# A change to a kernel

A Trainium2 kernel in Tile. Each change is traced through the code before it is run; then its result is given, and at the end why.

## The inputs

The reference program's inputs, by name, type and shape:

~~~text
L0_attn_hidden_states: float32 [4, 256, 512]
L0_attn_Wq: float32 [4096, 512]
L0_attn_Wk: float32 [1024, 512]
L0_attn_Wv: float32 [1024, 512]
L0_attn_Wo: float32 [512, 4096]
L0_attn_Wg: float32 [4096, 512]
L0_attn_Win: float32 [32, 512]
L0_attn_dt_bias: float32 [32]
L0_attn_A_log_bias: float32 [32]
L0_attn_gnorm_w: float32 [128]
L0_ffn_router_weight: float32 [64, 512]
L0_ffn_router_bias: float32 [64]
L0_ffn_expert_bias: float32 [64, 512]
L1_attn_in_proj_w: float32 [18560, 512]
L1_attn_conv_w: float32 [10240, 1, 4]
L1_attn_conv_b: float32 [10240]
L1_attn_dt_bias: float32 [128]
L1_attn_A_log: float32 [128]
L1_attn_D: float32 [128]
L1_attn_norm_w: float32 [8192]
L1_attn_out_proj_w: float32 [512, 8192]
L1_ffn_A: float32 [64, 16, 512]
L1_ffn_B: float32 [64, 512, 16]
L1_ffn_Wr: float32 [64, 512]
~~~

## The kernel

This version passes the check below. Parts that the changes do not touch are left out, as marked.

~~~python
from contextlib import ExitStack
from itertools import islice
import numpy as np
import concourse.bass as bass
import concourse.tile as tile
from concourse import mybir
from concourse.masks import make_identity
from concourse._compat import with_exitstack
F32 = mybir.dt.float32
F32R = mybir.dt.float32r
AF = mybir.ActivationFunctionType
ALU = mybir.AluOpType
AX = mybir.AxisListType
PSUM = bass.MemoryType.PSUM
P = 128
NB, SEQ, HID = 4, 256, 512
NT = NB * SEQ // P
KC = HID // P
HT = NT // 2
FREE = HT * P
EPS = 1e-5
GONE = -30000.0
YB = 3
LONE1, FIRST3, LONE3 = 3, 1, 2
PUMP = 1
AHEAD = 0
BANK1, BANK3 = "o", "x"
LATE = (0, 3)
STEP1 = "K S0 W T S1 S2 W G0 G1 K C K P U A0 K W P A1 T P P Q0 N0 W W N1 Q1 T T W K D F".split()
SIDE1 = "S0 W G0 T P K C W W P P W S1 K G1 S2 U P A0 N0 A1 P Q0 T W T F W N1 K Q1 T T D W W".split()
STEP3 = "W T0 M0 B I0 W I1 T1 O0 G0 W W O1 W M1 W P O2 W W G1 P W O3 D0 D1 W W".split()
SIDE3 = "T0 I0 I1 M0 P B P P O0 W O1 G0 T1 G1 W W P M1 O2 O3 W P W P D0 D1 E E".split()
def mid(ap, n):
    return ap.unsqueeze(1).to_broadcast([ap.shape[0], n, ap.shape[1]])
def last(ap, n):
    return ap.unsqueeze(2).to_broadcast([ap.shape[0], ap.shape[1], n])
class Ctx:
    pass
def constants(k, tc, pool):
    nc = tc.nc
    k.ident = pool.tile([P, P], F32, name="ident")
    make_identity(nc, k.ident)
    k.upper = pool.tile([P, P], F32, name="upper")
    nc.gpsimd.memset(k.upper, 1.0)
    nc.gpsimd.affine_select(
        out=k.upper, in_=k.upper, compare_op=ALU.is_ge, fill=0.0, base=0,
        pattern=[[1, P]], channel_multiplier=-1,
    )
    k.lower = pool.tile([P, P], F32, name="lower")
    nc.gpsimd.memset(k.lower, 1.0)
    nc.gpsimd.affine_select(
        out=k.lower, in_=k.lower, compare_op=ALU.is_gt, fill=0.0, base=0,
        pattern=[[-1, P]], channel_multiplier=1,
    )
    k.ones = pool.tile([P, 1], F32, name="ones")
    nc.gpsimd.memset(k.ones, 1.0)
    k.mean = pool.tile([P, P], F32R, name="mean")
    nc.vector.tensor_scalar(k.mean, k.ident, 0.0, 1.0 / P, ALU.mult, ALU.add)
    k.eps = pool.tile([P, 1], F32, name="eps")
    nc.gpsimd.memset(k.eps, EPS)
    k.neghalf = pool.tile([P, 4], F32, name="neghalf")
    nc.gpsimd.memset(k.neghalf, -0.5)
def moments(k, tc, t, tag):
    nc = tc.nc
    stats = k.small([P, 6], f"stats_{tag}_{t}", "ln_stats")
    nc.vector.bn_stats(stats, k.x[t])
    mv = k.small([P, 2], f"mv_{tag}_{t}", "ln_mv", 6)
    nc.vector.bn_aggr(mv, stats)
    rstd = k.small([P, 1], f"rstd_{tag}_{t}", "ln_rstd", 6)
    nc.gpsimd.tensor_scalar_add(rstd, mv[:, 1:2], EPS)
    nc.gpsimd.tensor_tensor(rstd, rstd, k.neghalf[:, 0:1], ALU.pow)
    return mv[:, 0:1], rstd
def centre(k, tc, t, of, tag, into="xn"):
    bufs = 1 if into == "xn" else 2
    xn = k.wk.tile([P, HID], F32, tag=into, name=f"xn_{tag}_{t}", bufs=bufs)
    tc.nc.vector.tensor_scalar(xn, k.x[t], *of, ALU.subtract, ALU.mult)
    return xn
def turned(k, tc, xn, name):
    ps = k.psum.tile([P, KC, P], F32, tag=k.bank, name=f"ps_{name}")
    for c in range(KC):
        tc.nc.tensor.transpose(ps[:, c, :], xn[:, c * P:(c + 1) * P], k.ident)
    return ps
def normalize(k, tc, half, tag, into=("xn",)):
# ... lines 84 to 88 left out
    yield
    for at, t in enumerate(tiles):
        xn = xns[at]
        ps = turned(k, tc, xn, f"xn_{tag}_{t}")
        hi, lo = (part[:, :, at * P:at * P + P] for part in k.xs[half])
        nc.scalar.copy(hi, ps)
        nc.vector.tensor_tensor(lo, ps, hi.bitcast(F32), ALU.subtract)
        if at + ahead < HT:
            xns.append(centre(k, tc, tiles[at + ahead], of[at + ahead], tag, into[at % ahead]))
        yield
def split(k, tc, w, name, tag, scale=None, late=False):
    nc = tc.nc
    n = w.shape[1]
    bufs = 3 if tag == "w" else 2
    hi = k.wp.tile([P, 2, HID], F32R, tag=tag + "h", name=f"{name}_h", bufs=bufs)[:, 0:n, :]
    lo = k.wp.tile([P, 2, HID], F32R, tag=tag + "l", name=f"{name}_l", bufs=bufs)[:, 0:n, :]
    if scale is None:
        high = nc.scalar.copy(hi, w)
        if late:
            tc.keep_in_program_order(high)
        nc.gpsimd.tensor_tensor(lo, w, hi.bitcast(F32), ALU.subtract)
    else:
        for i in range(n):
            high = nc.scalar.activation(hi[:, i, :], w[:, i, :], AF.Copy, scale=scale[i])
            nc.vector.scalar_tensor_tensor(
                lo[:, i, :], w[:, i, :], scale[i], hi[:, i, :].bitcast(F32),
                ALU.mult, ALU.subtract,
            )
            if late:
                tc.keep_in_program_order(high)
    return hi, lo
class Weights:
    def __init__(self, k, tc):
        self.k, self.tc = k, tc
        self.all, self.at, self.due = [], 0, -1
    def add(self, src, name, tag, scale=None):
        n = len(self.all)
        one = Ctx()
        one.src, one.name, one.tag, one.scale, one.raw = src, name, tag, scale, None
        self.all.append(one)
        def parts():
            self.until(n)
            return one.parts
        parts.n = n
        return parts
    def load(self, n):
        if n < len(self.all) and self.all[n].raw is None:
            one = self.all[n]
            one.raw = self.k.wp.tile([P, 2, HID], F32, tag="raw", name=f"raw_{one.name}")
            self.tc.nc.sync.dma_start(one.raw, one.src)
    def until(self, n):
        while self.at <= n:
            one = self.all[self.at]
            self.load(self.at)
            one.parts = split(self.k, self.tc, one.raw, one.name, one.tag, one.scale, self.at in LATE)
            one.raw = one
            self.at += 1
            self.load(self.at)
            self.load(self.at + 1)
    def step(self):
        if self.at <= self.due:
            self.until(self.at)
def chunk(w, n):
    return [part[:, n, :].rearrange("p (c m) -> p c m", c=KC) for part in w]
def proj(k, tc, w, half, name, tag="x"):
    bufs = 1 if tag in "ty" else 2
    ps = k.psum.tile([P, FREE], F32, tag=tag, name=f"ps_{name}", bufs=bufs)
    x = k.xs[half]
    terms = [(w[0], x[0]), (w[0], x[1]), (w[1], x[0])]
    for c in range(KC):
        for n, (a, b) in enumerate(terms):
            tc.nc.tensor.matmul(
                ps, a[:, c, :], b[:, c, :], start=(c == 0 and n == 0), stop=(c == KC - 1 and n == 2)
            )
    return ps
def steps_of(k, tc, half, w, n, bias, amp, top, dt, start, cum, tag, spare, weigh=False, into="xn"):
    nc = tc.nc
    ps = proj(k, tc, w, half, f"dt{tag}_{half}", k.bank)
    room = k.wk.tile([P, FREE], F32, tag=into, name=f"room{tag}_{half}", bufs=1 if into == "xn" else 2)
    vT = room[0:n, :]
    nc.vector.tensor_scalar_add(vT, ps[0:n, :], bias)
    yield
    ps = k.psum.tile([P, HT, n], F32, tag=k.bank, name=f"ps_v{tag}_{half}")
# ... lines 172 to 175 left out
    spare = k.wk.tile([P, FREE], F32, tag=spare, name=f"e{tag}_{half}", bufs=4)
# ... lines 177 to 182 left out
    k.act(e, e, AF.Exp, scale=-1.0)
# ... lines 184 to 195 left out
    al = spare[:, 0:HT * n].rearrange("p (t h) -> p t h", t=HT)
    nc.vector.tensor_tensor(al, dt.rearrange("p b z h -> p (b z) h"), mid(amp, HT), ALU.mult)
    yield
    ps = k.psum.tile([n, HT, P], F32, tag=k.bank, name=f"ps_cum{tag}_{half}")
    for t in range(HT):
        nc.tensor.matmul(ps[:, t, :], al[:, t, :], k.upper, start=True, stop=True)
    cumT = room[0:n, :]
    nc.scalar.copy(cumT, ps.rearrange("h t l -> h (t l)"))
    for z in range(2):
        nc.sync.dma_start(
            cum[z].rearrange("h (b l) -> h b l", b=2),
            cumT.rearrange("h (b z l) -> h z b l", b=2, z=2)[:, z],
        )
    ps = k.psum.tile([P, 2, 2, n], F32, tag=k.bank, name=f"ps_in{tag}_{half}")
    nc.tensor.matmul(
        ps.rearrange("p b z h -> p (b z h)"), k.upper, spare[:, 0:HT * n],
        start=True, stop=True,
    )
    within = start[:, 0:2].rearrange("p z h b -> p b z h")
# ... lines 215 to 217 left out
    ps = k.psum.tile([P, 2, n], F32, tag=k.bank, name=f"ps_tail{tag}_{half}")
    nc.tensor.matmul(ps, k.lower, al[:, 0::2, :], start=True, stop=True)
    if weigh:
        nc.vector.tensor_scalar_max(e, dt, 1.2e-38)
        k.act(e, e, AF.Ln)
        nc.vector.tensor_tensor(across, ps, e[:, :, 0, :], ALU.add)
        nc.vector.tensor_tensor(within, within, e, ALU.add)
    else:
        nc.vector.tensor_copy(across, ps)
    yield
def exponents(k, tc, cum, start, name):
    nc = tc.nc
    gb = k.wk.tile([P, 2, 4, P], F32, tag="gb", name=f"gb_{name}")
    nc.sync.dma_start(
        gb.rearrange("p z q l -> p z (q l)"),
        cum.rearrange("z h f -> z (h f)").partition_broadcast(P),
    )
    m = k.wk.tile([P, 3, 4, P], F32, tag="m", name=f"m_{name}")
    for blk, engine in enumerate((nc.vector, nc.gpsimd, nc.gpsimd)):
        at = start[:, blk].rearrange("p h b -> p (h b)")
        engine.tensor_tensor(m[:, blk], gb[:, min(blk, 1)], last(at, P), ALU.add)
    causal = m[:, 0:2].rearrange("p z q l -> p (z q) l")
    nc.gpsimd.affine_select(
        out=causal, in_=causal, compare_op=ALU.is_ge, fill=GONE, base=0,
        pattern=[[0, 8], [1, P]], channel_multiplier=-1,
    )
    k.act(m, m, AF.Exp)
    return m
def retention(k, tc, io, arrive, begun, done, tail):
    nc = tc.nc
    NH, NG = 32, 8
    with ExitStack() as st:
        only = st.enter_context(tc.tile_pool(name="s1", bufs=2))
        dram = st.enter_context(tc.tile_pool(name="s1d", bufs=1, space=bass.MemoryType.DRAM))
# ... lines 252 to 254 left out
        at = 2 * SEQ
        start = room[:, at:at + 3 * n].rearrange("p (a k h b) -> p a k h b", a=2, k=3, h=NH)
        qs = k.wk.tile([P, 2, 2, FREE], F32R, tag="big", name="qs")
        cum = [dram.tile([2, NH, FREE // 2], F32, name=f"cum1_{half}") for half in range(2)]
        arrive(0)
        bias = k.small([NH, 1], "dtb1")
        nc.sync.dma_start(bias, io["L0_attn_dt_bias"])
        amp = k.small([P, NH], "amp1")
        nc.sync.dma_start(amp, io["L0_attn_A_log_bias"].partition_broadcast(P))
        win = k.wk.tile([P, KC, P], F32, tag="yh", name="win", bufs=YB)
        nc.gpsimd.memset(win, 0.0)
        nc.sync.dma_start(win[:, :, 0:NH], io["L0_attn_Win"])
        k.act(amp, amp, AF.Exp)
        nc.vector.tensor_scalar_mul(amp, amp, -1.0)
        wd = [k.wk.tile([P, KC, P], F32R, tag="yl", name=f"win_{part}", bufs=YB) for part in "hl"]
        nc.scalar.copy(wd[0], win)
        nc.vector.tensor_tensor(wd[1], win, wd[0].bitcast(F32), ALU.subtract)
        def steps(half):
            dt = k.small([P, 2, 2, NH], f"dt1_{half}", "lg", 1)
            yield from steps_of(
                k, tc, half, wd, NH, bias, amp, None, dt, start[:, half], cum[half], "1", "y", True,
                "gb",
            )
        def rope(ps, hi, lo, name):
            ps = ps.rearrange("p (b s) -> p b s", b=2)
            t1 = k.wk.tile([P, 2, SEQ], F32, tag="cv", name=f"r1_{name}")
            one = nc.vector.tensor_tensor(t1, ps, mid(cos, 2), ALU.mult)
            if name == "k_0_0":
                tc.keep_in_program_order(one)
            t2 = k.wk.tile([P, 2, SEQ], F32, tag="xd", name=f"r2_{name}")
            nc.vector.tensor_tensor(t2[0:64], ps[64:128], mid(sin[64:128], 2), ALU.mult)
            nc.vector.tensor_tensor(t2[64:128], ps[0:64], mid(sin[0:64], 2), ALU.mult)
            nc.gpsimd.tensor_tensor(t1, t1, t2, ALU.add)
            t1 = t1.rearrange("p b s -> p (b s)")
            nc.scalar.copy(hi, t1)
            nc.vector.tensor_tensor(lo, t1, hi.bitcast(F32), ALU.subtract)
        def keys(g, half, w):
            nm = f"{g}_{half}"
            kk = [k.wk.tile([P, FREE], F32R, tag="a", name=f"k{part}_{nm}", bufs=4) for part in "hl"]
            rope(proj(k, tc, chunk(w, 0), half, f"k_{nm}"), *kk, f"k_{nm}")
            yield
            vT = k.wk.tile([P, FREE], F32, tag="sq", name=f"vT_{nm}", bufs=1)
            nc.scalar.copy(vT, proj(k, tc, chunk(w, 1), half, f"v_{nm}"))
            ps = k.psum.tile([P, HT, P], F32, tag="x", name=f"ps_vt_{nm}")
            for t in range(HT):
                nc.tensor.transpose(ps[:, t, :], vT[:, t * P:t * P + P], k.ident)
            v = [
                k.wk.tile([P, HT, P], F32R, tag="sg", name=f"v{part}_{nm}", bufs=4)
                for part in "hl"
            ]
            nc.scalar.copy(v[0], ps)
            nc.vector.tensor_tensor(v[1], ps, v[0].bitcast(F32), ALU.subtract)
            kv[half] = kk, v
            yield
        def decays(u):
            hs = slice(u.h0, u.h0 + 2)
            u.m = exponents(k, tc, cum[u.half][:, hs, :], start[:, u.half, :, hs], f"1_{u.name}")
        def queries(u, w, h):
            nm = f"q_{u.name}_{h}"
            rope(proj(k, tc, chunk(w, h), u.half, nm), qs[:, 0, h, :], qs[:, 1, h, :], nm)
        def gates(u, w, h, bank="x"):
            nc.scalar.copy(
                u.sg[:, h, :], proj(k, tc, chunk(w, h), u.half, f"g1_{u.name}_{h}", bank)
            )
        def scores(u, blk, tag):
            kh, kl = u.kk
            zj, zi = ((0, 0), (1, 1), (0, 1))[blk]
            ps = k.psum.tile([P, 4, P], F32, tag=tag, name=f"ps_sc_{u.name}_{blk}", bufs=1)
            for b in range(2):
                aj = slice((2 * b + zj) * P, (2 * b + zj) * P + P)
                ai = slice((2 * b + zi) * P, (2 * b + zi) * P + P)
                for i, (a, q) in enumerate(((kh, 0), (kh, 1), (kl, 0))):
                    nc.tensor.matmul(
                        ps[:, b::2, :], a[:, aj], qs[:, q, :, ai], start=(i == 0), stop=(i == 2)
                    )
            m = u.m[:, blk]
            nc.vector.tensor_tensor(m, m, ps, ALU.mult)
            hi = k.wk.tile([P, 4, P], F32R, tag="yh", name=f"mh_{u.name}_{blk}", bufs=YB)
            lo = k.wk.tile([P, 4, P], F32R, tag="yl", name=f"ml_{u.name}_{blk}", bufs=YB)
            nc.scalar.copy(hi, m)
            nc.vector.tensor_tensor(lo, m, hi.bitcast(F32), ALU.subtract)
            u.parts[blk] = hi, lo
        def attend(u, z):
            vh, vl = u.v
            blocks = (((0, 0),), ((0, 2), (1, 1)))[z]
            nm = f"{u.name}_{z}"
            ps = k.psum.tile([P, 4, P], F32, tag="g", name=f"ps_y1_{nm}")
            for b in range(2):
                terms = []
                for zj, blk in blocks:
                    mh, ml = u.parts[blk]
                    t = 2 * b + zj
                    terms += [(vh, mh, t), (vh, ml, t), (vl, mh, t)]
                for i, (a, m, t) in enumerate(terms):
                    nc.tensor.matmul(
                        ps[:, b::2, :], a[:, t, :], m[:, b::2, :],
# ... lines 351 to 353 left out
        def square(u, z):
            nm = f"{u.name}_{z}"
            ps = u.ps_y[z]
            sq = only.tile([P, 4, P], F32, tag="sq", name=f"sq1_{nm}", bufs=1)
            sh, sl = u.sq[z] = [
                k.wk.tile([P, 4, P], F32R, tag="sqs", name=f"s{part}1_{nm}") for part in "hl"
            ]
            nc.scalar.activation(sq, ps, AF.Square)
            nc.scalar.activation(sh, ps, AF.Square)
            nc.vector.tensor_tensor(sl, sq, sh.bitcast(F32), ALU.subtract)
            sg = u.sg.rearrange("p h (b z l) -> p z (h b) l", b=2, z=2)[:, z]
            nc.vector.tensor_tensor(sg, sg, ps, ALU.mult)
        def norm(u, z, tag):
            nm = f"{u.name}_{z}"
            sh, sl = u.sq[z]
            ps_m = k.psum.tile([P, 4, P], F32, tag=tag, name=f"ps_m1_{nm}", bufs=1)
            nc.tensor.matmul(ps_m, k.mean, sh, start=True, stop=False)
            nc.tensor.matmul(ps_m, k.mean, sl, start=False, stop=True)
            r = only.tile([P, 4, P], F32, tag="rms", name=f"rms1_{nm}")
            k.act(r, ps_m, AF.Ln, bias=k.eps)
            k.act(r, r, AF.Exp, scale=-0.5)
            sg = u.sg.rearrange("p h (b z l) -> p z (h b) l", b=2, z=2)[:, z]
            nc.vector.tensor_tensor(r, r, sg, ALU.mult)
            hi = k.wk.tile([P, 4, P], F32R, tag="y", name=f"yh1_{nm}", bufs=4)
            lo = k.wk.tile([P, 4, P], F32R, tag="y", name=f"yl1_{nm}", bufs=4)
            nc.scalar.copy(hi, r)
            nc.vector.tensor_tensor(lo, r, hi.bitcast(F32), ALU.subtract)
            u.y[z] = hi, lo
        def finish(u, z):
            wh, wl = u.w.o()
            yh, yl = u.y[z]
            for b in range(2):
                t = HT * u.half + 2 * b + z
                ps = k.psum.tile([P, HID], F32, tag="o", name=f"ps_o1_{u.name}_{z}{b}")
                i = 0
                for h in range(2):
                    for y, w in ((yh, wh), (yh, wl), (yl, wh)):
                        nc.tensor.matmul(
                            ps, y[:, 2 * h + b, :], w[:, h, :], start=(i == 0), stop=(i == 5)
# ... lines 393 to 397 left out
        for gs in [[g] for g in range(NG - LONE1)] + [range(NG - LONE1, NG)]:
            unit = [(g, hp, half) for g in gs for hp in range(2) for half in range(2)]
            if len(gs) > 1 or gs[0] == NG - 1:
                unit.sort(key=lambda one: one[2])
            for g, hp, half in unit:
                u = Ctx()
                u.g, u.hp, u.half, u.h0, u.name = g, hp, half, 4 * g + 2 * hp, f"{g}_{hp}_{half}"
                u.parts, u.ps_y, u.sq, u.y, u.r = {}, {}, {}, {}, {}
                units.append(u)
        before = None
        gnorm = k.small([P, 1], "gnorm")
        add = k.weights.add
        for u in units:
            if before is not None and (before.g, before.hp) == (u.g, u.hp):
                u.w = before.w
            else:
                u.w = w = Ctx()
                if u.hp == 0:
                    w.kv = add(io["L0_kv"][u.g], f"wkv_{u.name}", "w")
                w.q = add(io["L0_attn_Wq"][u.g, u.hp], f"wq_{u.name}", "w")
                w.g = add(io["L0_attn_Wg"][u.g, u.hp], f"wg_{u.name}", "w")
                w.o = add(io["L0_attn_Wo"][u.g, u.hp], f"wo1_{u.name}", "wo", (gnorm, gnorm))
            before = u
        k.weights.load(0)
        nc.sync.dma_start(cos, io["cos"])
        nc.sync.dma_start(sin, io["sin"])
        nc.sync.dma_start(gnorm, io["L0_attn_gnorm_w"])
        k.weights.load(1)
        for i in range(-1, len(units) + 1):
            before, u, after = (
                units[j] if 0 <= j < len(units) else None for j in (i - 1, i, i + 1)
            )
            first = after is not None and all(one.half != after.half for one in units[0:i + 1])
            new = iter(())
            k.bank = "x"
            if i < 0:
                for _ in normalize(k, tc, 0, "1", ("cv", "xd")):
                    pass
                k.weights.until(0)
# ... lines 437 to 439 left out
                k.weights.until(after.w.g.n)
            if after is not None and after.hp == 0:
                new = keys(after.g, after.half, after.w.kv())
            if first:
# ... lines 444 to 453 left out
            def ready():
                for _ in new:
                    pass
                after.kk, after.v = kv[after.half]
                decays(after)
            def close():
                finish(before, 1)
                if all(one.half != before.half for one in units[i:]):
                    done(before.half)
            def gate(u, h):
                if h == 0:
                    u.sg = only.tile([P, 2, FREE], F32, tag="sg", name=f"sg1_{u.name}", bufs=1)
                gates(u, u.w.g(), h, "x" if i >= 0 else "g")
            def silu():
                k.act(u.sg, u.sg, AF.Silu)
            def value(z):
                attend(u, z)
                square(u, z)
            k.bank = BANK1
            step = dict(
                S=lambda z: scores(u, z, "tyt"[z]), G=lambda h: i and gate(u, h), U=silu, A=value,
                N=lambda z: norm(u, z, "yt"[z]), F=lambda: finish(u, 0), C=close,
                Q=lambda h: queries(after, after.w.q(), h),
                K=lambda: next(new, None), D=ready, P=k.pump, T=lambda: k.pump(1, True),
                W=k.weights.step,
# ... lines 479 to 494 left out
def router(k, tc, io):
    nc = tc.nc
    NE = 64
    wr = k.room[:, 5 * SEQ:6 * SEQ].rearrange("p (c e) -> p c e", c=KC)
    nc.sync.dma_start(wr, io["L0_ffn_router_weight"])
    bias = k.room[:, 5 * SEQ - NE:5 * SEQ]
# ... lines 501 to 503 left out
    def route(half):
# ... lines 505 to 509 left out
        for at in range(HT + 1):
            if at:
                ps = k.psum.tile([P, NE], F32, tag=k.bank, name=f"ps_lg2_{tiles[at - 1]}")
# ... lines 513 to 518 left out
            if at < HT:
                tag, bufs = ("y", 4) if half else ("xd", 2)
                xT = k.wk.tile([P, KC, P], F32, tag=tag, name=f"xT_{tiles[at]}", bufs=bufs)
# ... lines 522 to 535 left out
        for at in range(HT):
# ... lines 537 to 541 left out
        ps = k.psum.tile([NE, HT, P], F32, tag=k.bank, name=f"ps_t2_{half}")
        for at in range(HT):
            nc.tensor.transpose(ps[:, at, :], lg[:, at, :], k.ident)
        wT = k.wk.tile([P, HT, P], F32, tag="xd", name=f"wT2_{half}")[0:NE]
        nc.scalar.copy(wT, ps)
        yield
        for at, t in enumerate(tiles):
# ... lines 549 to 552 left out
            ps = k.psum.tile([P, HID], F32, tag=k.bank, name=f"ps_o2_{t}")
# ... lines 554 to 557 left out
def state_space(k, tc, io):
    nc = tc.nc
    NH, NG, D = 128, 8, 64
    NC = 8
    TAPS = 4
    BS, CS = 64, 72
    cw = k.const.tile([P, 80, TAPS], F32, name="cw")
    nc.sync.dma_start(cw, io["L1_attn_conv_w"])
    cb = k.const.tile([P, 80], F32, name="cb")
    nc.sync.dma_start(cb, io["L1_attn_conv_b"])
    skip = k.const.tile([P, 64], F32, name="skip")
    nc.sync.dma_start(skip, io["L1_attn_D"])
    nw = k.const.tile([P, 64], F32, name="nw")
    nc.sync.dma_start(nw, io["L1_attn_norm_w"])
    bias = k.const.tile([NH, 1], F32, name="dtb3")
    nc.sync.dma_start(bias, io["L1_attn_dt_bias"])
    amp = k.const.tile([P, NH], F32, name="amp3")
    nc.sync.dma_start(amp, io["L1_attn_A_log"].partition_broadcast(P))
    dt, start, ready = {}, {}, set()
    cum = [k.dram.tile([2, NH, FREE // 2], F32, name=f"cum3_{half}") for half in range(2)]
    own = Ctx()
    def prepare(half):
# ... lines 580 to 583 left out
        raw = k.wk.tile([P, 1, FREE], F32, tag="xn", name=f"raw_wdt_{half}", bufs=1)
# ... lines 585 to 588 left out
        def room(size, name):
            if half == 0:
                return k.const.tile([P, size], F32, name=f"{name}3_0")
            return own.only.tile([P, size], F32, name=f"{name}3_1")
# ... lines 593 to 598 left out
        )
        ready.add(half)
    def conv(ps, out, ch):
        acc = k.wk.tile([P, 2, SEQ], F32, tag="cv", name=f"conv_{k.n}")
        k.n += 1
        ps = ps.rearrange("p (b s) -> p b s", b=2)
        nc.scalar.activation(acc, ps, AF.Copy, scale=cw[:, ch, TAPS - 1:TAPS])
        for j in range(1, TAPS):
            nc.vector.scalar_tensor_tensor(
                acc[:, :, j:], ps[:, :, :SEQ - j], cw[:, ch, TAPS - 1 - j:TAPS - j],
                acc[:, :, j:], ALU.mult, ALU.add,
            )
        k.act(out, acc.rearrange("p b s -> p (b s)"), AF.Silu, bias=cb[:, ch:ch + 1])
    def group(p):
        g, half = p.g, p.half
        bc = [
            k.wk.tile([P, FREE], F32, tag="y", name=f"bc_{g}_{half}_{n}", bufs=4) for n in range(2)
        ]
        for n, first in enumerate((BS, CS)):
            conv(proj(k, tc, chunk(p.w.bc(), n), half, f"bc_{g}_{half}_{n}"), bc[n], first + g)
        s = own.only.tile([P, 3, 2, P], F32, tag="cb", name=f"cb_{g}_{half}", bufs=2)
        for b in range(2):
            ps = k.psum.tile([P, 3, P], F32, tag="x", name=f"ps_cb_{g}_{half}_{b}")
            for n, (zs, zl) in enumerate(((0, 0), (1, 1), (0, 1))):
                fs, fl = (2 * b + zs) * P, (2 * b + zl) * P
                nc.tensor.matmul(
                    ps[:, n, :], bc[0][:, fs:fs + P], bc[1][:, fl:fl + P],
                    start=True, stop=True,
                )
            nc.scalar.copy(s[:, :, b, :], ps)
        cbs[g, half] = s
    def decays(p, n):
        hs = slice(2 * (p.ch + n), 2 * (p.ch + n) + 2)
        m = p.e.pop(n, None) or exponents(
            k, tc, cum[p.half][:, hs, :], start[p.half][:, :, hs], f"{p.name}_{n}"
        )
        mh = m.rearrange("p z (h b) l -> p z h (b l)", h=2)
        nc.vector.tensor_tensor(
            mh, mh, cbs[p.g, p.half].rearrange("p z b l -> p z (b l)").unsqueeze(2)
            .to_broadcast([P, 3, 2, 2 * P]), ALU.mult,
        )
        p.m.append(m)
    def inputs(p, n):
        xs = k.wk.tile([P, FREE], F32, tag="a", name=f"xs_{p.name}_{n}", bufs=4)
        conv(proj(k, tc, chunk(p.w.x(), n), p.half, f"x_{p.name}_{n}"), xs, p.ch + n)
        p.xs.append(xs)
    def gate(p, n):
        sg = k.wk.tile([P, FREE], F32, tag="sg", name=f"sg_{p.name}_{n}", bufs=4)
        k.act(sg, proj(k, tc, chunk(p.w.g(), n), p.half, f"g_{p.name}_{n}", "g"), AF.Silu)
        p.sg.append(sg)
    def turn(p, n):
        nm, ch, xs = f"{p.name}_{n}", p.ch + n, p.xs[n]
        ps = k.psum.tile([P, HT, P], F32, tag="t", name=f"ps_t_{nm}", bufs=1)
        for t in range(HT):
            nc.tensor.transpose(ps[:, t, :], xs[:, t * P:t * P + P], k.ident)
        xd = k.wk.tile([P, HT, 2, D], F32, tag="xd", name=f"xd_{nm}")
        nc.vector.tensor_tensor(
            xd, ps.rearrange("p t (h d) -> p t h d", h=2),
            dt[p.half][:, :, 2 * ch:2 * ch + 2].unsqueeze(3)
            .to_broadcast([P, HT, 2, D]), ALU.mult,
        )
        p.xd.append(xd)
    def mixer(p, n):
        nm, ch, xs, m, xd = f"{p.name}_{n}", p.ch + n, p.xs[n], p.m[n], p.xd[n]
        ps_y = k.psum.tile([P, HT, P], F32, tag="y", name=f"ps_y_{nm}", bufs=1)
        for b in range(2):
            for z, terms in ((0, ((0, 0),)), (1, ((0, 2), (1, 1)))):
                for i, (zs, blk) in enumerate(terms):
                    for h in range(2):
                        nc.tensor.matmul(
                            ps_y[h * D:h * D + D, 2 * b + z, :],
                            xd[:, 2 * b + zs, h, :], m[:, blk, 2 * h + b, :],
                            start=(i == 0), stop=(i == len(terms) - 1),
                        )
        nc.vector.scalar_tensor_tensor(
            xs, xs, skip[:, ch:ch + 1], ps_y.rearrange("p t l -> p (t l)"),
            ALU.mult, ALU.add,
        )
        nc.gpsimd.tensor_tensor(xs, xs, p.sg[n], ALU.mult)
        yh = k.wk.tile([P, FREE], F32R, tag="yh", name=f"yh_{nm}", bufs=YB)
        yl = k.wk.tile([P, FREE], F32R, tag="yl", name=f"yl_{nm}", bufs=YB)
        nc.scalar.copy(yh, xs)
        nc.vector.tensor_tensor(yl, xs, yh.bitcast(F32), ALU.subtract)
        p.y.append((yh, yl))
        if p.cp == 0 and n == 0:
            sqs[p.g, p.half] = k.wk.tile([P, FREE], F32, tag="sqs", name=f"sqs_{nm}")
            nc.scalar.activation(sqs[p.g, p.half], xs, AF.Square)
        else:
            sq = k.wk.tile([P, FREE], F32, tag="sq", name=f"sq3_{nm}", bufs=1)
            nc.scalar.activation(sq, xs, AF.Square)
            total = sqs[p.g, p.half]
            nc.gpsimd.tensor_tensor(total, total, sq, ALU.add)
    def scale(p):
        ps = k.psum.tile([P, HT], F32, tag="t", name=f"ps_m3_{p.name}", bufs=1)
        for t in range(HT):
            nc.tensor.matmul(
                ps[:, t:t + 1], sqs[p.g, p.half][:, t * P:t * P + P], k.ones,
                start=True, stop=True,
            )
        p.r = k.small([P, HT], f"r3_{p.name}", "r")
        nc.vector.tensor_scalar(p.r, ps, 1.0 / (NC * P), EPS, ALU.mult, ALU.add)
        nc.gpsimd.tensor_tensor(p.r, p.r, k.neghalf, ALU.pow)
    def output(p, t):
        if p.cp == 0 and t == 0:
            acc[p.g, p.half] = k.wk.tile([P, HT, HID], F32, tag="big", name=f"acc_{p.name}")
        if p.cp == NC // 2 - 1 and t == 0:
            scale(p)
        ps = k.psum.tile([P, HID], F32, tag="o", name=f"ps_o3_{p.name}_{t}")
        at = slice(t * P, t * P + P)
        i = 0
        for n in range(2):
            yh, yl = p.y[n]
            wh, wl = p.w.o()
            for y, w in ((yh, wh), (yh, wl), (yl, wh)):
                nc.tensor.matmul(ps, y[:, at], w[:, n, :], start=(i == 0), stop=(i == 5))
                i += 1
        a = acc[p.g, p.half][:, t, :]
        if p.cp == 0:
            nc.scalar.copy(a, ps)
        else:
            nc.vector.tensor_tensor(a, a, ps, ALU.add)
        if p.cp == NC // 2 - 1:
            xt = k.x[HT * p.half + t]
            nc.vector.scalar_tensor_tensor(xt, a, p.r[:, t:t + 1], xt, ALU.mult, ALU.add)
    add = k.weights.add
    cbs, sqs, acc = {}, {}, {}
    pairs = []
    order = [range(FIRST3 * NC // 2)]
    order += [[n] for n in range(order[0].stop, NG * NC // 2 - LONE3)]
    order += [range(NG * NC // 2 - LONE3, NG * NC // 2)]
    for together in order:
        pair = [(*divmod(n, NC // 2), half) for half in range(2) for n in together]
        for g, cp, half in pair:
            p = Ctx()
            p.g, p.cp, p.half, p.ch, p.name = g, cp, half, NC * g + 2 * cp, f"{g}_{cp}_{half}"
            p.e, p.m, p.xs, p.sg, p.xd, p.y = {}, [], [], [], [], []
            if pairs and (pairs[-1].g, pairs[-1].cp) == (g, cp):
                p.w = pairs[-1].w
            else:
                p.w = w = Ctx()
                if cp == 0:
                    w.bc = add(io["L1_attn_in_bc"][g], f"wbc_{p.name}", "w")
                w.x = add(io["L1_attn_in_x"][g, cp], f"wx_{p.name}", "w")
                w.g = add(io["L1_attn_in_gate"][g, cp], f"wg_{p.name}", "w")
                w.o = add(
                    io["L1_attn_out_proj_w"][g, cp], f"wo_{p.name}", "wo",
                    (nw[:, p.ch:p.ch + 1], nw[:, p.ch + 1:p.ch + 2]),
                )
            pairs.append(p)
    def run(done):
        with tc.tile_pool(name="s3", bufs=1, reuse_waits="tile") as own.only:
            for i in range(-1, len(pairs) + 1):
                k.bank = BANK3
                before, p, after = (
                    pairs[j] if 0 <= j < len(pairs) else None for j in (i - 1, i, i + 1)
                )
                if i + 2 < len(pairs):
                    k.weights.due = pairs[i + 2].w.g.n
                else:
                    k.weights.due = len(k.weights.all) - 1
                if after is not None and after.half not in ready:
                    k.pump(1000, True)
                def shared():
                    if after.cp == 0:
                        group(after)
                def put(t):
                    output(before, t)
                    if t == HT - 1 and all(one.half != before.half for one in pairs[i:]):
                        done(before.half)
                step = dict(
                    B=shared, I=lambda n: inputs(after, n), G=lambda n: gate(after, n),
                    D=lambda n: decays(after, n), T=lambda n: turn(p, n), M=lambda n: mixer(p, n),
                    O=put, W=k.weights.step, P=k.pump, E=lambda: k.pump(1, True),
                )
                for one in SIDE3 if k.side else STEP3:
                    who = {"T": p, "M": p, "O": before, "P": k, "E": k, "W": k}.get(one[0], after)
                    if who is not None and (i >= 0 or not AHEAD or one[0] not in "IG"):
                        step[one[0]](*(int(n) for n in one[1:]))
    def ahead(i):
        p = pairs[0]
        assert 0 in ready
        n = i % 2
        if i < 2:
            inputs(p, n)
        elif i < 4:
            gate(p, n)
        else:
            hs = slice(2 * (p.ch + n), 2 * (p.ch + n) + 2)
            p.e[n] = exponents(k, tc, cum[0][:, hs, :], start[0][:, :, hs], f"{p.name}_{n}")
    return ahead, prepare, run
def adapters(k, tc, io, out):
    nc = tc.nc
    NE, R = 64, 16
    NC = NE * R // P
    GONE = -3.0e38
    gates = [k.dram.tile([NE, FREE], F32, name=f"gates_{half}") for half in range(2)]
    own = Ctx()
    own.raw = []
    own.wa = [
        k.weights.add(io["L1_ffn_A"][:, c:c + 2, :], f"wa_{c}", "w" if c < 6 else "wo")
        for c in range(0, NC, 2)
    ]
    def prepare(half):
        if half == 0:
            parts = k.wk.tile([P, 2, KC, P], F32R, tag="big", name="wr4_parts")
            own.wr = parts[:, 0], parts[:, 1]
            wr = k.wk.tile([P, KC, P], F32, tag="xd", name="wr4")
            nc.gpsimd.memset(wr, 0.0)
            nc.sync.dma_start(wr[:, :, 0:NE], io["L1_ffn_Wr"])
            nc.scalar.copy(own.wr[0], wr)
            nc.gpsimd.tensor_tensor(own.wr[1], wr, own.wr[0].bitcast(F32), ALU.subtract)
            yield
        yield from normalize(k, tc, half, "4", ("xn", "cv", "cv"))
        chunks = iter(range(NC if half == 0 else 0))
        ps = proj(k, tc, own.wr, half, f"lg4_{half}", k.bank)
        lgT = k.wk.tile([P, FREE], F32, tag="xd", name=f"lgT_{half}")[0:NE, :]
        nc.scalar.copy(lgT, ps[0:NE, :])
        yield True
        ps = k.psum.tile([P, HT, NE], F32, tag=k.bank, name=f"ps_lgt4_{half}")
        for at in range(HT):
# ... lines 819 to 823 left out
        for at in range(HT):
# ... lines 825 to 840 left out
        ps = k.psum.tile([NE, HT, P], F32, tag=k.bank, name=f"ps_t4_{half}")
        for at in range(HT):
            nc.tensor.transpose(ps[:, at, :], lg[:, at, :], k.ident)
        gT = k.wk.tile([P, FREE], F32, tag="xd", name=f"gT_{half}")[0:NE, :]
# ... lines 845 to 850 left out
    def first(c):
        ps = proj(k, tc, chunk(own.wa[c // 2](), c % 2), 0, f"h4_0_{c}", "g")
        tag = "a" if c < 2 else "sg" if c < 4 else "y"
        own.raw.append(k.wk.tile([P, FREE], F32, tag=tag, name=f"raw4_{c}", bufs=4))
        nc.scalar.copy(own.raw[c], ps)
    def second():
        wide = k.wk.tile([P, 3, FREE], F32R, tag="m", name="wb_2h"), k.wk.tile([P, 3, FREE], F32R, tag="m", name="wb_2l")
        third = [part[:, 0:2, :] for part in wide]
        fourth = [
            k.wk.tile([P, 2, HID], F32R, tag="gb", name=f"wb_3{part}") for part in "hl"
        ]
        both = [k.wk.tile([P, 2, 2, HID], F32R, tag="big", name=f"wb_{n}") for n in range(2)]
        own.wb = [third, fourth] + [(part[:, 0], part[:, 1]) for part in both]
        for c, (hi, lo) in enumerate(own.wb):
            raw = k.wp.tile([P, 2, HID], F32, tag="raw", name=f"raw_wb_{c}")
# ... lines 866 to 868 left out
    def run():
        def room(tag, name):
            bufs = dict(a=4, sg=4, y=4, yh=YB, yl=YB)[tag]
            return k.wk.tile([P, FREE], F32R, tag=tag, name=name, bufs=bufs)
        while len(k.side) > 1:
            k.pump(1, True)
        second()
        def hidden(half):
            hid = []
            for c in range(NC):
                tag = ("cv", "sqs")[c % 2]
                gate = k.wk.tile([P, FREE], F32, tag=tag, name=f"gate_{half}_{c}")
                nc.sync.dma_start(
                    gate, gates[half][8 * c:8 * c + 8, :].unsqueeze(1).to_broadcast([8, R, FREE])
                )
                if half == 0:
                    ps = own.raw[c]
                else:
                    ps = proj(
                        k, tc, chunk(own.wa[c // 2](), c % 2), half, f"h4_{half}_{c}", "gtgy"[c % 4]
                    )
                nc.vector.tensor_tensor(gate, gate, ps, ALU.mult)
                tags = ("yh", "yl") if c < 3 else ("y", "y") if c == 7 else (("a", "a"), ("sg", "sg"))[(c + 1) % 2]
                hi, lo = (
                    room(tag, f"hid_{half}_{c}_{part}") for tag, part in zip(tags, "hl")
                )
                nc.scalar.copy(hi, gate)
                nc.vector.tensor_tensor(lo, gate, hi.bitcast(F32), ALU.subtract)
                hid.append((hi, lo))
            return hid
        for half in range(2):
            hid = hidden(half)
            if half == 0:
                k.pump(1000, True)
            for at in range(HT):
                t = HT * half + at
                cols = slice(at * P, at * P + P)
                ps = k.psum.tile([P, HID], F32, tag="o", name=f"ps_o4_{t}")
                i = 0
                for c in range(NC):
                    for h, w in ((0, 0), (0, 1), (1, 0)):
                        nc.tensor.matmul(
                            ps, hid[c][h][:, cols], own.wb[c // 2][w][:, c % 2, :],
                            start=(i == 0), stop=(i == 3 * NC - 1),
                        )
                        i += 1
                nc.vector.tensor_add(k.x[t], k.x[t], ps)
                nc.sync.dma_start(out[t * P:(t + 1) * P, :], k.x[t])
    return prepare, run
@with_exitstack
def tile_two_layers(ctx: ExitStack, tc: tile.TileContext, io: dict, out: bass.AP):
# ... lines 920 to 922 left out
    def behind(ins):
        for before in k.tables[0]:
            tc.add_manual_dep(
                ins.ins, before.ins.name,
                mybir.DependencyInfo(
                    mybir.DependencyClass.NoSync, mybir.DependencyReason.DATA
                ),
                reason="few table loads",
            )
        k.tables[1].append(ins)
    def act(out, in_, func, bias=0.0, scale=1.0):
        table = "silu_and_others" if func == AF.Silu else "natural_log_exp_and_others"
        if table != k.table:
            k.tables, k.table = (k.tables[1], []), table
            load = nc.scalar.preload_act_table_set(table)
            behind(load)
            k.tables = [load], []
        behind(nc.scalar.activation(out, in_, func, bias=bias, scale=scale))
    def small(shape, name, tag=None, bufs=None):
        pool = k.const if tag is None else k.smalls
        return pool.tile(shape, F32, name=name, **({} if tag is None else {"tag": tag, "bufs": bufs}))
    k.side, k.needs = [], None
    def pump(steps=1, table=False):
        while k.side and steps and (table or not k.needs):
            k.needs = next(k.side[0], k)
            if k.needs is k:
                k.side.pop(0)
                k.needs = None
            else:
                steps -= 1
    k.act, k.small, k.pump = act, small, pump
    k.n = 0
    k.const = ctx.enter_context(tc.tile_pool(name="const", bufs=1))
    k.smalls = ctx.enter_context(tc.tile_pool(name="smalls", bufs=3))
    k.dram = ctx.enter_context(tc.tile_pool(name="dram", bufs=1, space=bass.MemoryType.DRAM))
    k.psum = ctx.enter_context(tc.tile_pool(name="psum", bufs=2, space=PSUM))
    k.x = [k.const.tile([P, HID], F32, name=f"x_{t}") for t in range(NT)]
    def arrive(half):
        for t in range(HT * half, HT * half + HT):
            nc.sync.dma_start(k.x[t], io["L0_attn_hidden_states"][t * P:(t + 1) * P, :])
    k.xs = [
        [k.const.tile([P, KC, 2 * SEQ], F32R, name=f"xs_{h}_{part}") for part in ("hi", "lo")]
# ... lines 965 to 967 left out
    k.wp = ctx.enter_context(tc.tile_pool(name="weights", bufs=2))
    k.weights = Weights(k, tc)
    with tc.tile_pool(name="work", bufs=2) as k.wk:
        k.room = k.wk.tile([P, 8 * SEQ], F32, tag="big", name="room")
        of = Ctx()
        def begun():
            of.route = router(k, tc, io)
            of.ahead3, of.prepare3, of.run3 = state_space(k, tc, io)
            of.prepare4, of.run4 = adapters(k, tc, io, out)
        def done1(half):
            k.side += [of.route(half), of.prepare3(half)]
        def done3(half):
            k.side.append(of.prepare4(half))
# ... lines 981 to 984 left out
    def kxm(w):
        m = w.shape[0]
        return w.reshape(m, KC, P).transpose(2, 1, 0)
    def chunks(w):
        return w.reshape(-1, P, KC, P).transpose(0, 3, 2, 1).reshape(-1, P, HID)
    def paired(w):
        return w.reshape(8, -1, 2, P, HID).transpose(0, 1, 3, 2, 4)
    def both(a, b):
        return np.stack([a, b], axis=2)
# ... lines 994 to 1027 left out
def kernel(**inputs):
# ... lines 1029 to 1031 left out
    arrays, io = {}, {}
    for name, a in layouts({n: np.asarray(v) for n, v in inputs.items()}).items():
        arrays[f"in_{name}_dram"] = a
        io[name] = nc.dram_tensor(
            f"in_{name}_dram", a.shape, mybir.dt.from_np(a.dtype), kind="ExternalInput"
        ).ap()
    out = nc.dram_tensor("out_0_dram", (NB * SEQ, HID), F32, kind="ExternalOutput").ap()
# ... lines 1039 to 1043 left out
~~~

## The check

Each version is built for the chip and then run in the instruction-level simulator with its race detector on. The run must end, and the outputs must be finite and agree with the reference within bounds. A version can fail by a data race, a semaphore race, a deadlock, NaN or inf, wrong values, a read of memory that it has not written, or a refusal by the build. The simulator fills memory that was never written with NaN and refuses most reads of bytes that still belong to an earlier tile. Tile gives a tile its slot at its first write; tiles of one tag take their slots in the order in which the code first writes them, while other ready work may be reordered; a deadlock over slots is found when the kernel is built. The race detector takes semaphore waits and drains, with what follows from them, as order. Queue order serves between TensorE's matmuls and transposes, except in the row-tile case below; on another engine it does not order a compute instruction's write after an earlier compute instruction's read, whatever the distance. It also counts as data races, when nothing orders them, two engines on one PSUM bank and 32-partition quadrant, reads included; two matmuls from different row tiles of one tiling mode into one bank and quadrant; and two Pool instructions in which different Q7 cores both read or both write the same 16 partitions, the cores being counted from each operand's start partition. A wait on an engine's compute instruction covers its earlier compute instructions. Most reads of SBUF or PSUM bytes last written under another tensor's name are refused, padding included.

## Change 1, to the kernel above

~~~diff
--- before.py
+++ after.py
@@ -19,7 +19,7 @@
 HT = NT // 2
 FREE = HT * P
 EPS = 1e-5
-GONE = -30000.0
+NEVER = -3.0e38
 YB = 3
 LONE1, FIRST3, LONE3 = 3, 1, 2
 PUMP = 1
@@ -96,35 +96,25 @@
         if at + ahead < HT:
             xns.append(centre(k, tc, tiles[at + ahead], of[at + ahead], tag, into[at % ahead]))
         yield
-def split(k, tc, w, name, tag, scale=None, late=False):
+def split(k, tc, w, name, tag, late=False):
     nc = tc.nc
     n = w.shape[1]
     bufs = 3 if tag == "w" else 2
     hi = k.wp.tile([P, 2, HID], F32R, tag=tag + "h", name=f"{name}_h", bufs=bufs)[:, 0:n, :]
     lo = k.wp.tile([P, 2, HID], F32R, tag=tag + "l", name=f"{name}_l", bufs=bufs)[:, 0:n, :]
-    if scale is None:
-        high = nc.scalar.copy(hi, w)
-        if late:
-            tc.keep_in_program_order(high)
-        nc.gpsimd.tensor_tensor(lo, w, hi.bitcast(F32), ALU.subtract)
-    else:
-        for i in range(n):
-            high = nc.scalar.activation(hi[:, i, :], w[:, i, :], AF.Copy, scale=scale[i])
-            nc.vector.scalar_tensor_tensor(
-                lo[:, i, :], w[:, i, :], scale[i], hi[:, i, :].bitcast(F32),
-                ALU.mult, ALU.subtract,
-            )
-            if late:
-                tc.keep_in_program_order(high)
+    high = nc.scalar.copy(hi, w)
+    if late:
+        tc.keep_in_program_order(high)
+    nc.gpsimd.tensor_tensor(lo, w, hi.bitcast(F32), ALU.subtract)
     return hi, lo
 class Weights:
     def __init__(self, k, tc):
         self.k, self.tc = k, tc
         self.all, self.at, self.due = [], 0, -1
-    def add(self, src, name, tag, scale=None):
+    def add(self, src, name, tag):
         n = len(self.all)
         one = Ctx()
-        one.src, one.name, one.tag, one.scale, one.raw = src, name, tag, scale, None
+        one.src, one.name, one.tag, one.raw = src, name, tag, None
         self.all.append(one)
         def parts():
             self.until(n)
@@ -140,7 +130,7 @@
         while self.at <= n:
             one = self.all[self.at]
             self.load(self.at)
-            one.parts = split(self.k, self.tc, one.raw, one.name, one.tag, one.scale, self.at in LATE)
+            one.parts = split(self.k, self.tc, one.raw, one.name, one.tag, self.at in LATE)
             one.raw = one
             self.at += 1
             self.load(self.at)
@@ -225,23 +215,25 @@
     else:
         nc.vector.tensor_copy(across, ps)
     yield
-def exponents(k, tc, cum, start, name):
+def exponents(k, tc, cum, start, name, causal):
     nc = tc.nc
     gb = k.wk.tile([P, 2, 4, P], F32, tag="gb", name=f"gb_{name}")
     nc.sync.dma_start(
         gb.rearrange("p z q l -> p z (q l)"),
         cum.rearrange("z h f -> z (h f)").partition_broadcast(P),
     )
-    m = k.wk.tile([P, 3, 4, P], F32, tag="m", name=f"m_{name}")
-    for blk, engine in enumerate((nc.vector, nc.gpsimd, nc.gpsimd)):
-        at = start[:, blk].rearrange("p h b -> p (h b)")
-        engine.tensor_tensor(m[:, blk], gb[:, min(blk, 1)], last(at, P), ALU.add)
-    causal = m[:, 0:2].rearrange("p z q l -> p (z q) l")
-    nc.gpsimd.affine_select(
-        out=causal, in_=causal, compare_op=ALU.is_ge, fill=GONE, base=0,
-        pattern=[[0, 8], [1, P]], channel_multiplier=-1,
-    )
-    k.act(m, m, AF.Exp)
+    m = k.wk.tile([P, 3, 4, P] if causal else [P, 2, 3, 2, P], F32, tag="m", name=f"m_{name}")
+    if causal:
+        nc.gpsimd.affine_select(
+            out=m[:, 0:2].rearrange("p z q l -> p (z q) l"), in_=gb.rearrange("p z q l -> p (z q) l"),
+            compare_op=ALU.is_ge, fill=NEVER, base=0, pattern=[[0, 8], [1, P]], channel_multiplier=-1,
+        )
+    for blk in range(3):
+        for q in range(4):
+            h, b = divmod(q, 2)
+            to = m[:, blk, q, :] if causal else m[:, h, blk, b, :]
+            src = to if causal and blk < 2 else gb[:, min(blk, 1), q, :]
+            k.act(to, src, AF.Exp, bias=start[:, blk, h, b:b + 1])
     return m
 def retention(k, tc, io, arrive, begun, done, tail):
     nc = tc.nc
@@ -308,7 +300,7 @@
             yield
         def decays(u):
             hs = slice(u.h0, u.h0 + 2)
-            u.m = exponents(k, tc, cum[u.half][:, hs, :], start[:, u.half, :, hs], f"1_{u.name}")
+            u.m = exponents(k, tc, cum[u.half][:, hs, :], start[:, u.half, :, hs], f"1_{u.name}", True)
         def queries(u, w, h):
             nm = f"q_{u.name}_{h}"
             rope(proj(k, tc, chunk(w, h), u.half, nm), qs[:, 0, h, :], qs[:, 1, h, :], nm)
@@ -373,7 +365,7 @@
             k.act(r, ps_m, AF.Ln, bias=k.eps)
             k.act(r, r, AF.Exp, scale=-0.5)
             sg = u.sg.rearrange("p h (b z l) -> p z (h b) l", b=2, z=2)[:, z]
-            nc.vector.tensor_tensor(r, r, sg, ALU.mult)
+            nc.vector.scalar_tensor_tensor(r, r, gnorm, sg, ALU.mult, ALU.mult)
             hi = k.wk.tile([P, 4, P], F32R, tag="y", name=f"yh1_{nm}", bufs=4)
             lo = k.wk.tile([P, 4, P], F32R, tag="y", name=f"yl1_{nm}", bufs=4)
             nc.scalar.copy(hi, r)
@@ -416,7 +408,7 @@
                     w.kv = add(io["L0_kv"][u.g], f"wkv_{u.name}", "w")
                 w.q = add(io["L0_attn_Wq"][u.g, u.hp], f"wq_{u.name}", "w")
                 w.g = add(io["L0_attn_Wg"][u.g, u.hp], f"wg_{u.name}", "w")
-                w.o = add(io["L0_attn_Wo"][u.g, u.hp], f"wo1_{u.name}", "wo", (gnorm, gnorm))
+                w.o = add(io["L0_attn_Wo"][u.g, u.hp], f"wo1_{u.name}", "wo")
             before = u
         k.weights.load(0)
         nc.sync.dma_start(cos, io["cos"])
@@ -626,16 +618,21 @@
                     start=True, stop=True,
                 )
             nc.scalar.copy(s[:, :, b, :], ps)
+        causal = s[:, 0:2].rearrange("p z b l -> p (z b) l")
+        nc.gpsimd.affine_select(
+            out=causal, in_=causal, compare_op=ALU.is_ge, fill=0.0, base=0,
+            pattern=[[0, 4], [1, P]], channel_multiplier=-1,
+        )
         cbs[g, half] = s
     def decays(p, n):
         hs = slice(2 * (p.ch + n), 2 * (p.ch + n) + 2)
         m = p.e.pop(n, None) or exponents(
-            k, tc, cum[p.half][:, hs, :], start[p.half][:, :, hs], f"{p.name}_{n}"
+            k, tc, cum[p.half][:, hs, :], start[p.half][:, :, hs], f"{p.name}_{n}", False
         )
-        mh = m.rearrange("p z (h b) l -> p z h (b l)", h=2)
-        nc.vector.tensor_tensor(
-            mh, mh, cbs[p.g, p.half].rearrange("p z b l -> p z (b l)").unsqueeze(2)
-            .to_broadcast([P, 3, 2, 2 * P]), ALU.mult,
+        mh = m.rearrange("p h z b l -> p h (z b l)")
+        nc.vector.scalar_tensor_tensor(
+            mh, mh, 1.0, mid(cbs[p.g, p.half].rearrange("p z b l -> p (z b l)"), 2),
+            ALU.min, ALU.mult,
         )
         p.m.append(m)
     def inputs(p, n):
@@ -667,7 +664,7 @@
                     for h in range(2):
                         nc.tensor.matmul(
                             ps_y[h * D:h * D + D, 2 * b + z, :],
-                            xd[:, 2 * b + zs, h, :], m[:, blk, 2 * h + b, :],
+                            xd[:, 2 * b + zs, h, :], m[:, h, blk, b, :],
                             start=(i == 0), stop=(i == len(terms) - 1),
                         )
         nc.vector.scalar_tensor_tensor(
@@ -677,8 +674,9 @@
         nc.gpsimd.tensor_tensor(xs, xs, p.sg[n], ALU.mult)
         yh = k.wk.tile([P, FREE], F32R, tag="yh", name=f"yh_{nm}", bufs=YB)
         yl = k.wk.tile([P, FREE], F32R, tag="yl", name=f"yl_{nm}", bufs=YB)
-        nc.scalar.copy(yh, xs)
-        nc.vector.tensor_tensor(yl, xs, yh.bitcast(F32), ALU.subtract)
+        w = nw[:, ch:ch + 1]
+        nc.scalar.activation(yh, xs, AF.Copy, scale=w)
+        nc.vector.scalar_tensor_tensor(yl, xs, w, yh.bitcast(F32), ALU.mult, ALU.subtract)
         p.y.append((yh, yl))
         if p.cp == 0 and n == 0:
             sqs[p.g, p.half] = k.wk.tile([P, FREE], F32, tag="sqs", name=f"sqs_{nm}")
@@ -740,10 +738,7 @@
                     w.bc = add(io["L1_attn_in_bc"][g], f"wbc_{p.name}", "w")
                 w.x = add(io["L1_attn_in_x"][g, cp], f"wx_{p.name}", "w")
                 w.g = add(io["L1_attn_in_gate"][g, cp], f"wg_{p.name}", "w")
-                w.o = add(
-                    io["L1_attn_out_proj_w"][g, cp], f"wo_{p.name}", "wo",
-                    (nw[:, p.ch:p.ch + 1], nw[:, p.ch + 1:p.ch + 2]),
-                )
+                w.o = add(io["L1_attn_out_proj_w"][g, cp], f"wo_{p.name}", "wo")
             pairs.append(p)
     def run(done):
         with tc.tile_pool(name="s3", bufs=1, reuse_waits="tile") as own.only:
@@ -784,7 +779,7 @@
             gate(p, n)
         else:
             hs = slice(2 * (p.ch + n), 2 * (p.ch + n) + 2)
-            p.e[n] = exponents(k, tc, cum[0][:, hs, :], start[0][:, :, hs], f"{p.name}_{n}")
+            p.e[n] = exponents(k, tc, cum[0][:, hs, :], start[0][:, :, hs], f"{p.name}_{n}", False)
     return ahead, prepare, run
 def adapters(k, tc, io, out):
     nc = tc.nc
~~~

### Trace

1. The diff, hunk by hunk.
- `GONE` becomes `NEVER = -3.0e38`; `adapters` keeps its own local `GONE`.
- `split`, `Weights.add`, `until`: the `scale` path goes; every weight is split by ScalarE copy and GpSimd subtract, tags `wh/wl/woh/wol` unchanged.
- `exponents`: tag `m` is [P,3,4,P] or [P,2,3,2,P]; three adds go; a mask from `gb` into `m[:, 0:2]` when `causal`; twelve Exp with a pointer bias from `start`.
- Retention `decays` passes `True`.
- `norm`: `gnorm` multiplies `r`; `w.o` loses its scale.
- `group`: GpSimd mask with fill 0.0 on `s[:, 0:2]`, tag `cb`.
- State-space `decays`: no mask, `min` with 1.0, then multiply by `cbs`.
- `mixer`: index `m[:, h, blk, b, :]`; `nw` scales `yh`, `yl`.
- State-space `w.o` loses its scale; `ahead` passes `False`.

2. Names and space. Is `GONE` still read at module level? Its printed use in `exponents` is replaced, and `adapters` defines `GONE = -3.0e38` itself. Both shapes of `m` hold 1536 fp32, 6144 bytes a partition, as before. No pool tag is added.

3. `split` without scale. For a `wo` weight, `nc.scalar.copy(hi, w)` writes `hi` and GpSimd reads `w` and `hi`, all in SBUF, so the operands are legal for GpSimd. The raw tile is released after these two readers. `LATE = (0, 3)` now pins the single copy of weight 3, the first `wo`.

4. Does `gnorm` land on the same axis? In `finish`, `y[:, 2 * h + b, :]` is stationary and `w[:, h, :]` moving, both with the contraction on partitions. Scaling rows of `w` by `gnorm` equals scaling partitions of `r`, and `(r * gnorm) * sg` does that. The write `nc.sync.dma_start(gnorm, io["L0_attn_gnorm_w"])` stands before the unit loop that calls `norm`, and `gnorm` is bound in the enclosing function by then. All three inputs start at partition 0.

5. Does `nw` keep the norm statistics? In `mixer`, `yh = xs * w` and `yl = xs * w - yh`, with `ch = p.ch + n` matching the old `scale[i]` for chunk `n` of `w[:, n, :]`. `sqs` still squares the unscaled `xs`, so `scale(p)` is unchanged.

6. Causal `exponents`. `affine_select` writes `m[:, 0:2]`, eight rows of 128, from `gb`, which the DMA fills whole. It keeps column l ≥ partition p and fills `NEVER` elsewhere. Trip blk 0, q 0: in place, bias `start[:, 0, 0, 0:1]`. Trip blk 1, q 2: h 1, b 0. Trip blk 2, q 3: source `gb[:, 1, 3, :]`, bias `start[:, 2, 1, 1:2]`, the first write of that slice of `m`. The old view `"p h b -> p (h b)"` gave q = 2h + b, which `divmod(q, 2)` reproduces. A masked entry is -3.0e38 plus a small bias, finite, and its Exp is 0. Layer one keeps its values, and each bias is one SBUF element a partition.

7. Mask on `s`. ScalarE writes `s[:, :, b, :]` for b 0 and 1, so all of `s` is written before GpSimd masks four rows, (z b), matching `[0, 4]`. `bc[0][:, fs:fs + P]` puts the source step on partitions and the target step on columns, the same orientation as the old mask on `m`. Block 2 stays unmasked, as before.

8. Layout of the non-causal `m`. `to = m[:, h, blk, b, :]` covers 2 × 3 × 2 slices in twelve trips. `mh` is [P, 2, 768], and `mid(...)` broadcasts the 768 values (z b l) of `cbs` over h. `mixer` reads the same index order. Shapes agree, and one VectorE instruction has two SBUF tensor inputs from partition 0.

9. Does the `min` change kept entries? Kept entries are exp of cum[l] minus cum[p] for l ≥ p. `al = dt * amp` and in retention `amp` is negated after Exp; the state-space negation lies in the left-out part of `prepare`. A decay has a non-positive exponent there, so the value is at most 1 up to rounding, and the clamp moves it by rounding only. Whether state-space `weigh` is false is left out; `turn` multiplies by `dt` itself, which fits the unweighted form.

10. What do the unmasked entries hold? With `causal` false, `src = gb[:, min(blk, 1), q, :]` goes straight into Exp for blk 0 and 1. For l < p the exponent is the same difference with the sign reversed: the sum of dt × exp(A_log) over steps l+1 to p. At l = 0, p = 127 it sums 127 positive terms. Exp in fp32 overflows past about 88.7, a mean of 0.70 a step. With dt near 0.7 and exp(A_log) near 1 the corner reaches about 89; with dt near 1 or exp(A_log) of 2 it reaches 127 to 178. There are 128 heads, 4 batches and 2 diagonal blocks, and one is enough. The input values are not printed, so this rests on scale. The old code filled `GONE` over these entries before `k.act(m, m, AF.Exp)`, so it never formed them. The new code writes them to `m` unguarded.

11. Does the later line close it? `ALU.min` with 1.0 comes first, so inf becomes 1.0, and 1.0 times the masked 0.0 in `cbs` is 0. No inf × 0 is formed and the final output would be finite. The inf nevertheless is written by ScalarE into `m` and read back by VectorE as an operand. The Trainium skill, "ScalarE: Activation LUTs", gives exp a result for infinite inputs and no fault; whether a run stops on an infinite intermediate it does not say. The listed failure counts inf on the way, and the clamp acts one instruction after it.

12. Order and slots. Tile draws waits from the accesses of each added instruction: GpSimd after the `gb` DMA, ScalarE after GpSimd, the `s` mask after both copies. `gb` is now released by ScalarE, and when `causal` by GpSimd's `affine_select` too, rather than by the adds, and its tag is shared with `steps` and `second`. `k.act` chains point backward in program order and each `gb` reader follows its DMA directly, so slot waits form no cycle. No PSUM access is added or moved.

13. Weighing. Steps 2 to 9 and 12 close: layouts, scales, first writes and order hold. The open item is step 10, an Exp of a positive sum over up to 127 steps, independent of schedule and dependent only on input scale. It would be met at the first `D0` of layer two, blk 0. Should the sums stay under 88, or the inf be tolerated until `ALU.min` removes it, the version passes. The forecast is an inf in `m` on the way.

Verdict before the run: it produces NaN or inf (chance of passing: 36 in 100).

### Result

The version produced NaN or inf.

~~~text
NonfiniteError: dt.float32@gb_0_0_0_0_9037_set:[[1024, 128], [1, 128]]_acted has 1856 nonfinite elements, 11.328125%
~~~

## Trying a fix

Step 10 found it: `gb_0_0_0_0` is the state-space tile, `[[1024, 128], [1, 128]]` one slice of it, and 1856 of 16384 Exp results overflow. The exponent needs its cap before Exp; capping there keeps the mask on `cbs` and the new layout.

~~~diff
--- before.py
+++ after.py
@@ -234,5 +234,10 @@
             to = m[:, blk, q, :] if causal else m[:, h, blk, b, :]
             src = to if causal and blk < 2 else gb[:, min(blk, 1), q, :]
-            k.act(to, src, AF.Exp, bias=start[:, blk, h, b:b + 1])
+            at = start[:, blk, h, b:b + 1]
+            if causal or blk == 2:
+                k.act(to, src, AF.Exp, bias=at)
+            else:
+                nc.vector.tensor_scalar(to, src, at, 0.0, ALU.add, ALU.min)
+                k.act(to, to, AF.Exp)
     return m
 def retention(k, tc, io, arrive, begun, done, tail):
~~~

With the sum capped at 0, Exp of both diagonal blocks stays within 1, and `cbs` zeroes the masked part. Block 2 likely has only non-positive exponents. VectorE again makes the first write of `m`, as in the passing kernel, and no space is added. Eight more VectorE instructions per state-space `exponents` could shift the schedule; a fault elsewhere hidden by the early stop is the larger remaining risk. Chance of passing: 84 in 100.

The patched version passed the check.

The pass confirms the cap before Exp; the patched version was not run on a chip. It cures the fault, as the overflow is never formed. It gives up the fused bias on eight of twelve slices, where VectorE now adds. The pass shows only that block 2's exponents do not overflow; their sign stays a guess at left-out lines. The later `ALU.min` with 1.0 stays in `decays`, and whether it is still needed was not tested. An `affine_select` from `gb` ahead of Exp could serve too.

## Why change 1 failed

The deciding rule comes from the message: the run stops on a nonfinite activation result, before `ALU.min` with 1.0 can clamp it. The original kernel was protected by `fill=GONE` ahead of `k.act(m, m, AF.Exp)`. By the code's arithmetic min(inf, 1.0) × 0.0 is 0, so likely only the checker objects; on a chip this is not run.

The trace in hindsight. Step 10 decided it. Its figures recount: 88.7 / 127 = 0.70, 127 × 0.7 = 89, doubled 178. It guessed the input scale, and with step 9 it rested on the left-out sign of state-space `amp`. The result settles both doubts of step 13: the sums exceed 88.7, and the inf is refused at the activation, before the VectorE read of step 11. The site in step 13, the first `D0` and blk 0, is unconfirmed: `ahead` would build a tile of the same name if it ran for that step, its call is left out, and the message gives no block. The patched version keeps the edits of steps 3 to 8, and they ran to an output within bounds. No second fault showed.

To carry over. When a causal mask moves from before an Exp of cumulative decays to after it, compute the exponent at the far masked corner: the simulator stops on an inf in the activation's result even if a later `min` would clamp it.
